# A change to a kernel

A Trainium2 kernel in raw Bass. Each change is traced through the code before it is run; then its result is given, and at the end why.

## The inputs

From the reference program:

~~~python
kernel_name = 'mk_adj_preln_d1_adj_r2_0b76ef'
_drawn_inputs = setup_inputs
def setup_inputs(seed: int=0):
    np.random.seed(seed)
    _w = jnp.asarray
    def _rec_inputs():
        import jax
        import jax.numpy as jnp
        _gk = jax.random.key(seed)
        x = -0.0005207 + 1.001 * jax.random.normal(jax.random.fold_in(_gk, 1), (4096, 128), jnp.float32)
        _w = (1.0 + jnp.arange(4096, dtype=jnp.float32)) ** (-0.5)
        _w = _w / _w.mean()
        _pij = jnp.clip(0.00195312 * _w[:, None] * _w[None, :], 0.0, 1.0)
        _a = jax.random.uniform(jax.random.fold_in(_gk, 2), (4096, 4096)) < _pij
        adj = _a.astype(jnp.int32)
        return (x, adj)
    x, adj = _rec_inputs()
    def _L0_gnn_setup():
        import jax, jax.numpy as jnp
        import numpy as np
        N, IN_DIM, OUT_DIM = (4096, 128, 128)
        NEG_INF = -1000000000.0
        key = jax.random.key(seed)
        k1, k2, k3, k4 = jax.random.split(key, 4)
        X = jax.random.normal(k1, (N, IN_DIM), dtype=jnp.float32)
        A = jax.random.randint(k2, (N, N), 0, 2).astype(jnp.int32)
        W_fc = jax.random.normal(k3, (IN_DIM, OUT_DIM), dtype=jnp.float32) * (1.0 / np.sqrt(IN_DIM))
        b_fc = jnp.zeros((OUT_DIM,), dtype=jnp.float32)
        w_att = jax.random.normal(k4, (2 * OUT_DIM,), dtype=jnp.float32) * (1.0 / np.sqrt(2 * OUT_DIM))
        b_att = jnp.zeros((), dtype=jnp.float32)
        return {'X': X, 'A': A, 'W_fc': W_fc, 'b_fc': b_fc, 'w_att': w_att, 'b_att': b_att}
    _L0_gnn_all = _L0_gnn_setup()
    _L0_gnn_in = {k: v for k, v in _L0_gnn_all.items() if k in ('W_fc', 'b_fc', 'w_att', 'b_att')}
    del _L0_gnn_all
    return {'x': x, 'adj': adj, 'L0_gnn_W_fc': _L0_gnn_in['W_fc'], 'L0_gnn_b_fc': _L0_gnn_in['b_fc'], 'L0_gnn_w_att': _L0_gnn_in['w_att'], 'L0_gnn_b_att': _L0_gnn_in['b_att']}
def setup_inputs(seed=0):
    import zlib
    import numpy as np
    out = dict(_drawn_inputs(seed))
    spreads = {'L0_gnn_b_fc': (0.0, 0.1)}
    factors = {}
    for name, (base, spread) in spreads.items():
        noise = np.random.default_rng([zlib.crc32(name.encode()), seed]).standard_normal(out[name].shape)
        drawn = base * np.exp(spread * noise) if base else spread * noise
        out[name] = jnp.asarray(drawn.astype(out[name].dtype))
    for name, factor in factors.items():
        out[name] = (out[name] * factor).astype(out[name].dtype)
    return out
~~~

## The kernel

This version passes the check below. Parts that the changes do not touch are left out, as marked.

~~~python
from contextlib import ExitStack
import concourse.bass as bass
from concourse import mybir
P = 128
BLOCK = 512
ALU = mybir.AluOpType
ACT = mybir.ActivationFunctionType
BF16 = mybir.dt.bfloat16
F32 = mybir.dt.float32
F32R = mybir.dt.float32r
I32 = mybir.dt.int32
AX_X = mybir.AxisListType.X
RMAX = bass.bass_isa.ReduceOp.max
# ... lines 14 to 26 stand in the diff
        step = 4 if width == 1 else 1
        out += [(g, t, step) for t in range(0, tiles, step)]
    return out
def gnn_kernel(nc, x, adj_0, adj_1, adj_2, adj, w_fc, w_fc_t, b_fc, w_att, a_att, b_att, out):
    N, D = x.shape
    T = N // P
# ... lines 33 to 38 stand in the diff
    COUNT = [sum(u[0] == g for u in UNITS) for g in range(len(GROUPS))]
    LAST = len(UNITS) - 1
    LAST_GROUP = len(GROUPS) - 1
    SPLITS = [(0, 1), (1, 2), (2, 4)] + [(t, t + PER) for t in range(PER, T, PER)]
    assert D == P and all(c % 2 == 0 for c in COUNT)
    def split_of(t):
        return next(i for i, (t0, t1) in enumerate(SPLITS) if t0 <= t < t1)
# ... lines 46 to 49 left out
    with ExitStack() as ctx:
        def sb(name, shape, dt):
            return ctx.enter_context(nc.sbuf_tensor(name, shape, dt))
        def sem(name):
            return ctx.enter_context(nc.semaphore(name))
        ring = sb("ring", [P, RING, 4 * BLOCK], I32)
        mask = sb("mask", [P, MASKS, 4 * BLOCK], F32R)
        mask_16 = mask[:].rearrange("p m n -> p (m n)").bitcast(BF16).rearrange("p (m n two) -> p m n two", m=MASKS, two=2)
        x_sb = sb("x_sb", [P, T, D], F32)
        relu = sb("relu", [P, T, D], F32)
        high = sb("high", [P, T, D], F32R)
        low = sb("low", [P, T, D], F32R)
        weighted = sb("weighted", [P, 2, PER * D], F32)
        high_bits = sb("high_bits", [P, 2, PER * D], I32)
        row_sum = weighted[:, 0, :].rearrange("p (t d) -> p t d", t=PER)
        ones_over_n = weighted[:, 1, 0:P]
        sums_T = sb("sums_T", [P, 4, BLOCK], F32)
        den_rows = sb("den_rows", [P, BLOCK], F32)
        w_cols = sb("w_cols", [P, T, 32], BF16)
        pick = sb("pick", [P, 4], F32)
        ones_col = sb("ones_col", [P, 1], F32)
        w_sb = sb("w_sb", [P, D], F32)
        w_T = sb("w_T", [P, D], F32)
        a_cols = sb("a_cols", [P, 2], F32)
# ... lines 74 to 83 stand in the diff
        neg_mean = sb("neg_mean", [P, T], F32)
        mean_diff = sb("mean_diff", [P, T], F32)
        var = sb("var", [P, T], F32)
        rstd = sb("rstd", [P, T], F32)
        minus_half_var = sb("minus_half_var", [P, T], F32)
        newton = sb("newton", [P, T], F32)
        seed = sb("seed", [P, T], I32)
        d_dot = sb("d_dot", [P, T], F32)
        d_raw = sb("d_raw", [P, T], F32)
# ... lines 93 to 109 stand in the diff
        wide = ring[:].rearrange("p r n -> p (r n)").rearrange("p (b j) -> p b j", j=N)
        gen_adj = wide[:, 0, :]
        gen_d = wide[:, 1, :].bitcast(F32)
        gen_score = wide[:, 2, :].bitcast(F32)
# ... lines 114 to 120 stand in the diff
        gen_inv_sum = sb("gen_inv_sum", [P, 1], F32)
        d_scratch = nc.dram_tensor("d_scratch", [P, T], F32)
# ... lines 123 to 130 stand in the diff
        ps_gen_sums = bank[:, 2, 0:P]
        ps_gen = bank[:, 3, 0:D]
# ... lines 133 to 144 stand in the diff
        v_in_psum = sem("v_in_psum")
        vector_chain = sem("vector_chain")
# ... lines 147 to 157 stand in the diff
        weighted_ready = sem("weighted_ready")
        high_bits_ready = sem("high_bits_ready")
        high_ready = sem("high_ready")
        low_ready = sem("low_ready")
        masks_ready = sem("masks_ready")
# ... lines 163 to 165 left out
        pairs_done = sem("pairs_done")
# ... lines 167 to 170 left out
        results_ready = sem("results_ready")
        last_results_ready = sem("last_results_ready")
        row_sum_ready = sem("row_sum_ready")
        mean_in_psum = sem("mean_in_psum")
        mean_wide_ready = sem("mean_wide_ready")
        mean_H_in_psum = sem("mean_H_in_psum")
        neg_min_ready = sem("neg_min_ready")
        neg_min_all_ready = sem("neg_min_all_ready")
        path_chosen = sem("path_chosen")
        out_stored = sem("out_stored")
# ... lines 181 to 187 left out
        gen_chain = sem("gen_chain")
# ... lines 189 to 195 left out
        gen_result_ready = sem("gen_result_ready")
        gen_out_stored = sem("gen_out_stored")
        x_v = x.rearrange("(p t) d -> p t d", p=P)
        out_v = out.rearrange("(p t) d -> p t d", p=P)
        adj_v = adj.rearrange("(p t) j -> p t j", p=P)
# ... lines 201 to 208 stand in the diff
                if n >= RING:
                    sp.wait_ge(masks_ready, n - RING + 1)
                if n < LAST:
                    cols = step * GROUPS[g][1] * BLOCK
                    sp.dma_start(ring[:, slot, 0:cols], adj_g[g][t0 // step]).then_inc(adj_landed[slot], 16)
                else:
# ... lines 215 to 220 stand in the diff
                sp.wait_ge(gen_d_ready, 1)
                sp.dma_start(d_scratch.ap(), d_logit[:]).then_inc(gen_d_stored, 16)
                sp.wait_ge(gen_d_stored, 16)
                sp.dma_start(gen_d, d_scratch.ap().rearrange("p t -> (p t)").partition_broadcast(P)).then_inc(gen_d_landed, 16)
                sp.wait_ge(out_stored, 16 * (BLOCKS - 1 + PER))
                with sp.Fori(0, T) as s:
                    sp.wait_ge(gen_tile_free, s + 1)
                    sp.dma_start(gen_adj, adj_v[:, bass.ds(s, 1), :].rearrange("p o j -> p (o j)")).then_inc(gen_rows_landed, 16)
                    sp.dma_start(gen_x[:], x_v[:, bass.ds(s, 1), :].rearrange("p o d -> p (o d)")).then_inc(gen_rows_landed, 16)
                    sp.wait_ge(gen_result_ready, s + 1)
                    sp.dma_start(out_v[:, bass.ds(s, 1), :].rearrange("p o d -> p (o d)"), gen_x[:]).then_inc(gen_out_stored, 16)
                    sp.wait_ge(gen_out_stored, s * 16 + 16)
                    sp.sem_inc(gen_tile_free, 1)
# ... lines 234 to 295 stand in the diff
                        act.wait_ge(products_done, b0)
                    nc.scalar.copy(sums_T[:, b, :], bank[:, b, :]).then_inc(sums_copied, 1)
                if g < LAST_GROUP:
                    act.wait_ge(pairs_done, pairs_before(g + 1))
# ... lines 300 to 306 stand in the diff
            act.wait_ge(out_stored, 16 * (BLOCKS - 1 + PER))
            act.wait_ge(path_chosen, 1)
            general = act.value_load(flag[0:1, 0:1], min_val=0, max_val=1)
            with act.If(general != 0):
                with act.Fori(0, T) as s:
                    act.wait_ge(gen_scores_ready, s + 1)
                    nc.scalar.activation(gen_prob, gen_score, ACT.Exp, bias=gen_neg_max[:],
                                         accum_out=gen_sum[:]).then_inc(gen_probs_ready, 1)
# ... lines 315 to 323 left out
        def _(dve):
            chain = [0]
            def link(ins):
                chain[0] += 1
                ins.then_inc(vector_chain, 1)
                dve.wait_ge(vector_chain, chain[0])
            def mask_unit(n):
                g, _, step = UNITS[n]
                cols = step * GROUPS[g][1] * BLOCK
                dve.wait_ge(adj_landed[n % RING], 16 * (n // RING + 1))
                if n >= MASKS:
# ... lines 335 to 344 stand in the diff
                dve.wait_ge(weighted_ready, u + 1)
                if u >= 2:
                    dve.wait_ge(high_ready, u - 1)
                nc.vector.tensor_scalar(high_bits[:, u % 2, 0:cols], weighted[:, u % 2, 0:cols].bitcast(I32), HIGH_BITS, None,
                                        ALU.bitwise_and).then_inc(high_bits_ready, 1)
                dve.wait_ge(high_bits_ready, u + 1)
                nc.vector.tensor_tensor(low[:, t0:t1, :].rearrange("p t d -> p (t d)"), weighted[:, u % 2, 0:cols],
                                        high_bits[:, u % 2, 0:cols].bitcast(F32), ALU.subtract).then_inc(low_ready, 1)
# ... lines 353 to 362 left out
            def result_of(g, b, done):
                b0, width = GROUPS[g]
                k = b0 + b
                for m in range(PER):
                    row = x_sb[:, k * PER + m, :]
                    col = slice(m * width + b, m * width + b + 1)
                    nc.vector.scalar_tensor_tensor(out=row, in0=mean_H[:], scalar=is_empty[:, col], in1=row,
                                                   op0=ALU.mult, op1=ALU.add).then_inc(vector_chain, 1)
                    chain[0] += 1
                dve.wait_ge(products_done, k + 1)
                dve.wait_ge(vector_chain, chain[0])
                for m in range(PER):
                    row = x_sb[:, k * PER + m, :]
                    col = slice(m * width + b, m * width + b + 1)
                    last = nc.vector.scalar_tensor_tensor(out=row, in0=bank[:, OUT_BANK + k % 2, m * D:(m + 1) * D],
                                                          scalar=inv_den[:, col], in1=row, op0=ALU.mult, op1=ALU.add)
                    if done is last_results_ready:
# ... lines 380 to 472 stand in the diff
                            t = local * PER + i
                            if local == 0:
                                last = nc.vector.tensor_scalar(row_sum[:, i, :], relu[:, t, :], rstd[:, t:t + 1], None, ALU.mult)
                            else:
                                last = nc.vector.scalar_tensor_tensor(out=row_sum[:, i, :], in0=relu[:, t, :], scalar=rstd[:, t:t + 1],
                                                                      in1=row_sum[:, i, :], op0=ALU.mult, op1=ALU.add)
                        link(last)
                    if local == CHUNKS:
# ... lines 481 to 483 left out
                        nc.vector.tensor_tensor(row_sum[:, 0, :], row_sum[:, 0, :], row_sum[:, 1, :], ALU.add).then_inc(row_sum_ready, 1)
                    if local == 12:
                        dve.wait_ge(mean_in_psum, 1)
                        nc.vector.tensor_copy(mean_wide[:], ps_mean).then_inc(mean_wide_ready, 1)
                    if local == 14:
                        dve.wait_ge(mean_H_in_psum, 1)
# ... lines 490 to 508 stand in the diff
            inverse_of(LAST_GROUP)
            result_of(LAST_GROUP, 0, last_results_ready)
            dve.wait_ge(path_chosen, 1)
            general = dve.value_load(flag[0:1, 0:1], min_val=0, max_val=1)
            with dve.If(general != 0):
# ... lines 514 to 519 left out
                for t in range(T):
                    last = nc.vector.scalar_tensor_tensor(out=low[:, t, :], in0=relu[:, t, :], scalar=1.0, in1=v_rows[:, 0, :],
                                                          op0=ALU.mult, op1=ALU.mult, accum_out=s_logit[:, t:t + 1])
                last.then_inc(gen_setup, 1)
                dve.wait_ge(gen_setup, 2)
                nc.vector.tensor_scalar(s_logit[:], s_logit[:], b_logits[:, 0:1], None, ALU.add).then_inc(gen_setup, 1)
                dve.wait_ge(gen_setup, 3)
                dve.wait_ge(gen_d_landed, 16)
# ... lines 528 to 534 stand in the diff
                                                   op0=ALU.is_gt, op1=ALU.mult).then_inc(gen_chain, 1)
                    dve.wait_ge(gen_chain, s * 6 + 2)
                    nc.vector.tensor_scalar(gen_score, gen_adj, 0.0, 1.0, ALU.is_gt, ALU.subtract).then_inc(gen_chain, 1)
                    dve.wait_ge(gen_chain, s * 6 + 3)
# ... lines 539 to 545 stand in the diff
                    dve.wait_ge(gen_chain, s * 6 + 6)
                    dve.wait_ge(gen_out_in_psum, s + 1)
                    nc.vector.scalar_tensor_tensor(out=gen_x[:], in0=ps_gen, scalar=gen_inv_sum[:], in1=gen_x[:],
                                                   op0=ALU.mult, op1=ALU.add).then_inc(gen_result_ready, 1)
            dve.end_ifs()
        @block.tensor
        def _(pe):
            pe.wait_ge(w_T_landed, 16)
# ... lines 554 to 564 stand in the diff
                if n < LAST:
                    pe.wait_ge(masks_ready, n + 1)
                for i in range(step):
                    t = t0 + i
                    if n == LAST:
# ... lines 570 to 580 left out
                    for b in range(width):
                        cols = slice((i * width + b) * BLOCK, (i * width + b + 1) * BLOCK)
                        last = nc.tensor.matmul(bank[:, b, :], low[:, t, :], mask[:, n % MASKS, cols],
                                                start=False, stop=(t == T - 1))
                        if t == T - 1:
                            last.then_inc(sums_done, 1)
            def denominators(first):
                g = UNITS[first][0]
# ... lines 589 to 596 stand in the diff
                        t = t0 + q // width
                        last = nc.tensor.matmul(bank[32 * q:32 * q + 32, DEN_BANK, :], w_cols[:, t, :],
                                                mask_16[:, n % MASKS, q * BLOCK:(q + 1) * BLOCK, 1],
                                                start=(n == FIRST[g]), stop=(n == FIRST[g] + COUNT[g] - 1),
                                                tile_position=(0, 32 * q))
# ... lines 602 to 613 left out
            def products(g, b):
# ... lines 615 to 618 left out
                for m in range(PER):
                    last = nc.tensor.matmul(bank[:, OUT_BANK + k % 2, m * D:(m + 1) * D],
                                            sums_T[:, b, m * P:(m + 1) * P], w_sb[:], start=True, stop=True)
                last.then_inc(products_done, 1)
            for n in range(0, LAST, 2):
                g = UNITS[n][0]
                sums(n)
# ... lines 626 to 647 stand in the diff
                        products(1, 2)
            products(LAST_GROUP, 0)
            den_columns(LAST_GROUP)
            pe.wait_ge(path_chosen, 1)
            general = pe.value_load(flag[0:1, 0:1], min_val=0, max_val=1)
# ... lines 653 to 675 left out
def kernel(x, adj, L0_gnn_W_fc, L0_gnn_b_fc, L0_gnn_w_att, L0_gnn_b_att):
# ... lines 677 to 681 left out
    a, b_att = np.asarray(L0_gnn_w_att), np.asarray(L0_gnn_b_att)
    n, d = x.shape
    tiles = n // P
    adj_t = adj.reshape(P, tiles, P, tiles).transpose(3, 2, 1, 0).reshape(tiles, P, n)
    parts = {}
    for g, (b0, width) in enumerate(GROUPS):
        step = 4 if width == 1 else 1
# ... lines 689 to 695 left out
    ins = [nc.dram_tensor(k, v.shape, mybir.dt.from_np(v.dtype), kind="ExternalInput").ap() for k, v in arrays.items()]
# ... lines 697 to 699 left out
~~~

## The check

Each version is built for the chip and then run in the instruction-level simulator with its race detector on. The run must end, and the outputs must be finite and agree with the reference within bounds. A version can fail by a data race, a semaphore race, a deadlock, NaN or inf, wrong values, a read of memory that it has not written, or a refusal by the build. The simulator fills memory that was never written with NaN and refuses most reads of bytes that still belong to an earlier tile.

## Change 1, to the kernel above

~~~diff
--- before.py
+++ after.py
@@ -14,13 +14,14 @@
 NEG_INF = -1.0e9
 EPS = 1.0e-5
 TINY = 1.0e-30
-MAX_SPREAD = 40.0
+MAX_SPREAD = 60.0
 LOWEST_SCORE = -9.0e8
 HALF_NORM = 5.7
 HIGH_BITS = -4096
 GROUPS = [(0, 4), (4, 3), (7, 1)]
 RING = 10
 MASKS = 4
+STAGES = [(0, 4), (4, 16), (16, 32)]
 def units_of(tiles):
     out = []
     for g, (_, width) in enumerate(GROUPS):
@@ -33,6 +34,7 @@
     BLOCKS = N // BLOCK
     PER = BLOCK // P
     CHUNKS = T // PER
+    STAGE_OF = [next(k for k, (t0, t1) in enumerate(STAGES) if t0 <= t < t1) for t in range(T)]
     adj_g = [adj_0, adj_1, adj_2]
     UNITS = units_of(T)
     FIRST = [min(n for n, u in enumerate(UNITS) if u[0] == g) for g in range(len(GROUPS))]
@@ -74,10 +76,13 @@
         a_wide = sb("a_wide", [P, 2, P], F32)
         v_rows = sb("v_rows", [P, 2, D], F32)
         product = sb("product", [P, D], F32)
-        b_row = sb("b_row", [P, D], F32)
-        a_row = sb("a_row", [P, 2, D], F32)
+        line = sb("line", [1, 3 * D + 1], F32)
+        lines = sb("lines", [P, 3 * D + 1], F32)
+        b_row = lines[:, 0:D]
+        a_row = lines[:, D:3 * D].rearrange("p (c d) -> p c d", c=2)
+        b_att_col = lines[:, 3 * D:3 * D + 1]
         ident = sb("ident", [P, P], F32)
-        minus_ones = sb("minus_ones", [1, P], F32)
+        ones_row = sb("ones_row", [1, P], F32)
         mean_wide = sb("mean_wide", [P, P], F32)
         mean_H = sb("mean_H", [P, D], F32)
         stats = sb("stats", [P, T, 6], F32)
@@ -93,17 +98,15 @@
         w_j = sb("w_j", [P, T], F32)
         w_rest = sb("w_rest", [P, T], F32)
         w_over_std = sb("w_over_std", [P, T], F32)
-        d_max = sb("d_max", [P, 1], F32)
-        d_top = sb("d_top", [1, 1], F32)
-        minus_D = sb("minus_D", [P, 1], F32)
+        dst_square = sb("dst_square", [P, 1], F32)
+        minus_bound = sb("minus_bound", [P, 1], F32)
         den = sb("den", [P, 16], F32)
         is_empty = sb("is_empty", [P, 16], F32)
         inv_den = sb("inv_den", [P, 16], F32)
         neg_min = sb("neg_min", [P, 1], F32)
         neg_min_all = sb("neg_min_all", [P, 1], F32)
-        ab_prod = sb("ab_prod", [P, 2, D], F32)
+        ab_prod = a_wide[:]
         b_logits = sb("b_logits", [P, 2], F32)
-        b_att_col = sb("b_att_col", [P, 1], F32)
         v_square = sb("v_square", [P, 1], F32)
         fits = sb("fits", [P, 2], F32)
         flag = sb("flag", [P, 1], I32)
@@ -114,7 +117,7 @@
         gen_prob = wide[:, 3, :].bitcast(F32)
         d_logit = sb("d_logit", [P, T], F32)
         s_logit = sb("s_logit", [P, T], F32)
-        gen_x = sb("gen_x", [P, D], F32)
+        gen_x = mean_wide
         gen_sums_T = sums_T[:, 0, 0:P]
         gen_neg_max = sb("gen_neg_max", [P, 1], F32)
         gen_sum = sb("gen_sum", [P, 1], F32)
@@ -123,8 +126,7 @@
         bank = ctx.enter_context(nc.psum_tensor("bank", [P, 8, BLOCK], F32))
         DEN_BANK, OUT_BANK, SMALL_BANK = 4, 5, 7
         ps_v = bank[:, 5, 0:2 * D]
-        ps_d_max = bank[0:1, 6, 0:P]
-        ps_minus_D = bank[:, 6, P:P + 1]
+        ps_lines = bank[:, 6, 0:3 * D + 1]
         ps_mean = bank[:, 7, P:2 * P]
         ps_mean_H = bank[:, 7, 2 * P:3 * P]
         ps_transposed = [bank[:, i, :] for i in range(2)]
@@ -133,12 +135,12 @@
         w_T_landed = sem("w_T_landed")
         a_cols_landed = sem("a_cols_landed")
         w_landed = sem("w_landed")
-        b_landed = sem("b_landed")
-        att_landed = sem("att_landed")
-        x_landed = [sem(f"x_landed{k}") for k in range(CHUNKS)]
+        line_landed = sem("line_landed")
+        x_landed = [sem(f"x_landed{k}") for k in range(len(STAGES))]
         adj_landed = [sem(f"adj_landed{c}") for c in range(RING)]
         last_landed = [sem(f"last_landed{i}") for i in range(4)]
         cleared = sem("cleared")
+        ones_ready = sem("ones_ready")
         pick_set = sem("pick_set")
         constants_ready = sem("constants_ready")
         a_wide_ready = sem("a_wide_ready")
@@ -147,11 +149,10 @@
         pool_chain = sem("pool_chain")
         means_ready = sem("means_ready")
         relu_ready = sem("relu_ready")
-        d_max_ready = sem("d_max_ready")
-        d_max_row_ready = sem("d_max_row_ready")
-        d_top_ready = sem("d_top_ready")
-        D_in_psum = sem("D_in_psum")
-        D_ready = sem("D_ready")
+        v_rows_ready = sem("v_rows_ready")
+        lines_in_psum = sem("lines_in_psum")
+        lines_ready = sem("lines_ready")
+        d_ready = sem("d_ready")
         w_ready = sem("w_ready")
         w_over_std_ready = sem("w_over_std_ready")
         w_cols_ready = sem("w_cols_ready")
@@ -201,8 +202,8 @@
         block = ctx.enter_context(nc.Block())
         @block.sync
         def _(sp):
-            for k in range(CHUNKS):
-                tiles = slice(k * PER, (k + 1) * PER)
+            for k in range(2):
+                tiles = slice(*STAGES[k])
                 sp.dma_start(x_sb[:, tiles, :], x_v[:, tiles, :]).then_inc(x_landed[k], 16)
             for n, (g, t0, step) in enumerate(UNITS):
                 slot = n % RING
@@ -215,6 +216,17 @@
                     for i in range(step):
                         cols = slice(i * BLOCK, (i + 1) * BLOCK)
                         sp.dma_start(ring[:, slot, cols], adj_g[g][t0 // step][:, cols]).then_inc(last_landed[i], 16)
+                if n == 2:
+                    tiles = slice(*STAGES[2])
+                    sp.dma_start(x_sb[:, tiles, :], x_v[:, tiles, :]).then_inc(x_landed[2], 16)
+            for k in range(BLOCKS - 1):
+                sp.wait_ge(results_ready, k + 1)
+                rows = slice(k * PER, (k + 1) * PER)
+                sp.dma_start(out_v[:, rows, :], x_sb[:, rows, :]).then_inc(out_stored, 16)
+            for m in range(1, PER, 2):
+                row = (BLOCKS - 1) * PER + m
+                sp.wait_ge(last_results_ready, m + 1)
+                sp.dma_start(out_v[:, row, :], x_sb[:, row, :]).then_inc(out_stored, 16)
             sp.wait_ge(path_chosen, 1)
             general = sp.value_load(flag[0:1, 0:1], min_val=0, max_val=1)
             with sp.If(general != 0):
@@ -234,62 +246,73 @@
             sp.end_ifs()
         @block.gpsimd
         def _(pool):
+            nc.gpsimd.memset(ones_row[:], 1.0).then_inc(ones_ready, 1)
             nc.gpsimd.memset(ident[:], 0.0).then_inc(cleared, 1)
             nc.gpsimd.memset(pick[:], 0.0).then_inc(cleared, 1)
             nc.gpsimd.memset(ones_col[:], 1.0).then_inc(cleared, 1)
-            nc.gpsimd.memset(minus_ones[:], -1.0).then_inc(cleared, 1)
             nc.gpsimd.memset(w_cols[:].rearrange("p t c -> p (t c)").bitcast(F32), 0.0).then_inc(cleared, 1)
-            pool.wait_ge(cleared, 5)
+            pool.wait_ge(a_cols_landed, 16)
+            nc.gpsimd.tensor_copy(a_wide[:], a_cols[:].unsqueeze(2).to_broadcast([P, 2, P])).then_inc(a_wide_ready, 1)
+            pool.wait_ge(a_wide_ready, 1)
+            pool.wait_ge(cleared, 4)
             for q in range(4):
                 nc.gpsimd.memset(pick[32 * q:32 * q + 32, q:q + 1], 1.0).then_inc(pick_set, 1)
             pool.wait_ge(pick_set, 4)
             nc.gpsimd.affine_select(out=ident[:], in_=ident[:], compare_op=ALU.not_equal, fill=1.0, base=0,
                                     pattern=[[-1, P]], channel_multiplier=1).then_inc(constants_ready, 1)
-            pool.wait_ge(w_ready, 1)
-            nc.gpsimd.tensor_copy(w_cols[:, :, 0], w_j[:]).then_inc(pool_chain, 1)
-            pool.wait_ge(pool_chain, 1)
-            nc.gpsimd.tensor_tensor(w_rest[:], w_j[:], w_cols[:, :, 0], ALU.subtract).then_inc(pool_chain, 1)
-            pool.wait_ge(pool_chain, 2)
-            nc.gpsimd.tensor_copy(w_cols[:, :, 1], w_rest[:]).then_inc(pool_chain, 1)
-            pool.wait_ge(pool_chain, 3)
-            nc.gpsimd.tensor_tensor(w_cols[:, :, 2], w_rest[:], w_cols[:, :, 1], ALU.subtract).then_inc(w_cols_ready, 1)
+            for k, (t0, t1) in enumerate(STAGES):
+                tiles = slice(t0, t1)
+                pool.wait_ge(w_ready, k + 1)
+                nc.gpsimd.tensor_copy(w_cols[:, tiles, 0], w_j[:, tiles]).then_inc(pool_chain, 1)
+                pool.wait_ge(pool_chain, 3 * k + 1)
+                nc.gpsimd.tensor_tensor(w_rest[:, tiles], w_j[:, tiles], w_cols[:, tiles, 0], ALU.subtract).then_inc(pool_chain, 1)
+                pool.wait_ge(pool_chain, 3 * k + 2)
+                nc.gpsimd.tensor_copy(w_cols[:, tiles, 1], w_rest[:, tiles]).then_inc(pool_chain, 1)
+                pool.wait_ge(pool_chain, 3 * k + 3)
+                nc.gpsimd.tensor_tensor(w_cols[:, tiles, 2], w_rest[:, tiles], w_cols[:, tiles, 1], ALU.subtract).then_inc(w_cols_ready, 1)
             pool.wait_ge(neg_min_ready, 1)
             nc.gpsimd.partition_all_reduce(neg_min_all[:], neg_min[:], P, RMAX).then_inc(neg_min_all_ready, 1)
         @block.scalar
         def _(act):
             act.dma_start(w_T[:], w_fc_t).then_inc(w_T_landed, 16)
             act.dma_start(a_cols[:], a_att).then_inc(a_cols_landed, 16)
+            act.dma_start(line[:, 0:D], b_fc.unsqueeze(0)).then_inc(line_landed, 16)
+            act.dma_start(line[:, D:3 * D], w_att.unsqueeze(0)).then_inc(line_landed, 16)
+            act.dma_start(line[:, 3 * D:3 * D + 1], b_att.unsqueeze(0)).then_inc(line_landed, 16)
             act.dma_start(w_sb[:], w_fc).then_inc(w_landed, 16)
-            act.dma_start(b_row[:], b_fc.partition_broadcast(P)).then_inc(b_landed, 16)
-            act.dma_start(a_row[:].rearrange("p c d -> p (c d)"), w_att.partition_broadcast(P)).then_inc(att_landed, 16)
-            act.dma_start(b_att_col[:], b_att.partition_broadcast(P)).then_inc(att_landed, 16)
-            for t in range(T):
-                if t % (2 * PER) == 0:
-                    act.wait_ge(means_ready, t // (2 * PER) + 1)
-                nc.scalar.activation(relu[:, t, :], x_sb[:, t, :], ACT.Relu, bias=neg_mean[:, t:t + 1]).then_inc(relu_ready, 1)
-            act.wait_ge(D_ready, 1)
-            nc.scalar.activation(w_j[:], d_raw[:], ACT.Exp, bias=minus_D[:]).then_inc(w_ready, 1)
-            act.wait_ge(w_over_std_ready, 1)
-            for u in range(len(SPLITS) + 1):
-                if u < len(SPLITS):
-                    t0, t1 = SPLITS[u]
-                    if u >= 2:
-                        act.wait_ge(low_ready, u - 1)
-                    for t in range(t0, t1):
-                        at = slice((t - t0) * D, (t - t0 + 1) * D)
-                        last = nc.scalar.activation(weighted[:, u % 2, at], relu[:, t, :], ACT.Copy, scale=w_over_std[:, t:t + 1])
-                    last.then_inc(weighted_ready, 1)
-                if u >= 1:
-                    t0, t1 = SPLITS[u - 1]
-                    act.wait_ge(high_bits_ready, u)
-                    nc.scalar.copy(high[:, t0:t1, :].rearrange("p t d -> p (t d)"),
-                                   high_bits[:, (u - 1) % 2, 0:(t1 - t0) * D].bitcast(F32)).then_inc(high_ready, 1)
+            def weigh(u):
+                t0, t1 = SPLITS[u]
+                if u >= 2:
+                    act.wait_ge(low_ready, u - 1)
+                for t in range(t0, t1):
+                    at = slice((t - t0) * D, (t - t0 + 1) * D)
+                    last = nc.scalar.activation(weighted[:, u % 2, at], relu[:, t, :], ACT.Copy, scale=w_over_std[:, t:t + 1])
+                last.then_inc(weighted_ready, 1)
+            def take_high(u):
+                t0, t1 = SPLITS[u]
+                act.wait_ge(high_bits_ready, u + 1)
+                nc.scalar.copy(high[:, t0:t1, :].rearrange("p t d -> p (t d)"),
+                               high_bits[:, u % 2, 0:(t1 - t0) * D].bitcast(F32)).then_inc(high_ready, 1)
+            for k, (t0, t1) in enumerate(STAGES):
+                act.wait_ge(means_ready, k + 1)
+                for t in range(t0, t1):
+                    nc.scalar.activation(relu[:, t, :], x_sb[:, t, :], ACT.Relu, bias=neg_mean[:, t:t + 1]).then_inc(relu_ready, 1)
+                if k == 0:
+                    act.wait_ge(v_in_psum, 1)
+                    nc.scalar.copy(v_rows[:].rearrange("p c d -> p (c d)"), ps_v).then_inc(v_rows_ready, 1)
+                act.wait_ge(d_ready, k + 1)
+                nc.scalar.activation(w_j[:, t0:t1], d_raw[:, t0:t1], ACT.Exp, bias=minus_bound[:]).then_inc(w_ready, 1)
+                act.wait_ge(w_over_std_ready, k + 1)
+                first, after = split_of(t0), split_of(t1 - 1) + 1
+                for u in range(first, after):
+                    weigh(u)
+                    if u > first:
+                        take_high(u - 1)
+                take_high(after - 1)
+                if k == 0:
+                    act.wait_ge(lines_in_psum, 1)
+                    nc.scalar.copy(lines[:], ps_lines).then_inc(lines_ready, 1)
             for g, (b0, width) in enumerate(GROUPS):
-                if g > 0:
-                    for k in range(b0 - GROUPS[g - 1][1], b0):
-                        act.wait_ge(results_ready, k + 1)
-                        rows = slice(k * PER, (k + 1) * PER)
-                        act.dma_start(out_v[:, rows, :], x_sb[:, rows, :]).then_inc(out_stored, 16)
                 for b in range(width):
                     act.wait_ge(sums_done, banks_before(g) + b + 1)
                     if g > 0:
@@ -300,7 +323,7 @@
                     if g > 0:
                         act.wait_ge(den_in_psum, g)
                     nc.scalar.copy(den_rows[:], bank[:, DEN_BANK, :]).then_inc(den_rows_ready, 1)
-            for m in range(PER):
+            for m in range(0, PER, 2):
                 row = (BLOCKS - 1) * PER + m
                 act.wait_ge(last_results_ready, m + 1)
                 act.dma_start(out_v[:, row, :], x_sb[:, row, :]).then_inc(out_stored, 16)
@@ -335,10 +358,71 @@
                     dve.wait_ge(pairs_done, (n - MASKS) // 2 + 1)
                 nc.vector.tensor_scalar(mask[:, n % MASKS, 0:cols], ring[:, n % RING, 0:cols], 0.0, None,
                                         ALU.is_gt).then_inc(masks_ready, 1)
-            def mask_quarter(i):
+            def mask_quarter(n, i):
                 cols = slice(i * BLOCK, (i + 1) * BLOCK)
-                dve.wait_ge(adj_landed[0], 16)
-                return nc.vector.tensor_scalar(mask[:, 0, cols], ring[:, 0, cols], 0.0, None, ALU.is_gt)
+                if i == 0:
+                    dve.wait_ge(adj_landed[n % RING], 16)
+                    if n >= MASKS:
+                        dve.wait_ge(pairs_done, (n - MASKS) // 2 + 1)
+                last = nc.vector.tensor_scalar(mask[:, n % MASKS, cols], ring[:, n % RING, cols], 0.0, None, ALU.is_gt)
+                if i == 3:
+                    last.then_inc(masks_ready, 1)
+            def stats_of(t):
+                if t in (STAGES[1][0], STAGES[2][0]):
+                    dve.wait_ge(x_landed[STAGE_OF[t]], 16)
+                return nc.vector.bn_stats(stats[:, t, :], x_sb[:, t, :])
+            def dot_of(t):
+                if t == 0:
+                    dve.wait_ge(v_rows_ready, 1)
+                dve.wait_ge(relu_ready, t + 1)
+                return nc.vector.scalar_tensor_tensor(out=low[:, t, :], in0=relu[:, t, :], scalar=1.0, in1=v_rows[:, 1, :],
+                                                      op0=ALU.mult, op1=ALU.mult, accum_out=d_dot[:, t:t + 1])
+            def moments(k, last_stats):
+                tiles = slice(*STAGES[k])
+                link(last_stats)
+                nc.vector.tensor_tensor(mean_diff[:, tiles], stats[:, tiles, 4], stats[:, tiles, 1], ALU.subtract)
+                nc.vector.tensor_tensor(var[:, tiles], stats[:, tiles, 2], stats[:, tiles, 5], ALU.add)
+                link(nc.vector.tensor_tensor(neg_mean[:, tiles], stats[:, tiles, 4], stats[:, tiles, 1], ALU.add))
+                nc.vector.scalar_tensor_tensor(out=mean_diff[:, tiles], in0=mean_diff[:, tiles], scalar=0.25, in1=mean_diff[:, tiles],
+                                               op0=ALU.mult, op1=ALU.mult)
+                nc.vector.tensor_scalar(var[:, tiles], var[:, tiles], 1.0 / D, EPS, ALU.mult, ALU.add)
+                link(nc.vector.tensor_scalar(neg_mean[:, tiles], neg_mean[:, tiles], -0.5, None, ALU.mult))
+                dve.sem_inc(means_ready, 1)
+                link(nc.vector.tensor_tensor(var[:, tiles], var[:, tiles], mean_diff[:, tiles], ALU.add))
+                nc.vector.tensor_scalar(minus_half_var[:, tiles], var[:, tiles], -0.5, None, ALU.mult)
+                link(nc.vector.tensor_scalar(seed[:, tiles], var[:, tiles].bitcast(I32), 1, None, ALU.logical_shift_right))
+                link(nc.vector.tensor_scalar(rstd[:, tiles].bitcast(I32), seed[:, tiles], -1.0, float(0x5F3759DF), ALU.mult, ALU.add))
+                for i in range(9):
+                    if i % 3 == 0:
+                        step = nc.vector.tensor_tensor(newton[:, tiles], rstd[:, tiles], rstd[:, tiles], ALU.mult)
+                    elif i % 3 == 1:
+                        step = nc.vector.tensor_tensor(newton[:, tiles], newton[:, tiles], minus_half_var[:, tiles], ALU.mult)
+                    else:
+                        step = nc.vector.scalar_tensor_tensor(out=rstd[:, tiles], in0=newton[:, tiles], scalar=1.5, in1=rstd[:, tiles],
+                                                              op0=ALU.add, op1=ALU.mult)
+                    chain[0] += 1
+                    step.then_inc(vector_chain, 1)
+                    if k == 0 and i < 6:
+                        stats_of(STAGES[1][0] + i)
+                    elif k == 0 and i == 6:
+                        dve.wait_ge(v_rows_ready, 1)
+                        nc.vector.scalar_tensor_tensor(out=product[:], in0=v_rows[:, 1, :], scalar=0.0, in1=v_rows[:, 1, :],
+                                                       op0=ALU.max, op1=ALU.mult, accum_out=dst_square[:])
+                    elif k == 0:
+                        dot_of(i - 7)
+                    elif k == 1 and i < 8:
+                        mask_quarter(2 + i // 4, i % 4)
+                    elif k == 2 and i < 8:
+                        mask_quarter(9 + i // 4, i % 4)
+                    dve.wait_ge(vector_chain, chain[0])
+            def scores(k, last_dot):
+                tiles = slice(*STAGES[k])
+                link(last_dot)
+                nc.vector.tensor_tensor(d_raw[:, tiles], d_dot[:, tiles], rstd[:, tiles], ALU.mult).then_inc(d_ready, 1)
+            def row_weights(k):
+                tiles = slice(*STAGES[k])
+                dve.wait_ge(w_ready, k + 1)
+                nc.vector.tensor_tensor(w_over_std[:, tiles], w_j[:, tiles], rstd[:, tiles], ALU.mult).then_inc(w_over_std_ready, 1)
             def split(u):
                 t0, t1 = SPLITS[u]
                 cols = (t1 - t0) * D
@@ -380,93 +464,68 @@
                         last.then_inc(done, 1)
                 if done is results_ready:
                     last.then_inc(done, 1)
-            for k in range(CHUNKS):
-                dve.wait_ge(x_landed[k], 16)
-                for t in range(k * PER, (k + 1) * PER):
-                    last = nc.vector.bn_stats(stats[:, t, :], x_sb[:, t, :])
-                if k % 2 == 1:
-                    link(last)
-                    tiles = slice((k - 1) * PER, (k + 1) * PER)
-                    link(nc.vector.tensor_tensor(neg_mean[:, tiles], stats[:, tiles, 4], stats[:, tiles, 1], ALU.add))
-                    link(nc.vector.tensor_scalar(neg_mean[:, tiles], neg_mean[:, tiles], -0.5, None, ALU.mult))
-                    dve.sem_inc(means_ready, 1)
-                if k == 1:
-                    dve.wait_ge(a_cols_landed, 16)
-                    nc.vector.tensor_copy(a_wide[:], a_cols[:].unsqueeze(2).to_broadcast([P, 2, P])).then_inc(a_wide_ready, 1)
-            link(nc.vector.tensor_tensor(mean_diff[:], stats[:, :, 4], stats[:, :, 1], ALU.subtract))
-            link(nc.vector.tensor_tensor(var[:], stats[:, :, 2], stats[:, :, 5], ALU.add))
-            link(nc.vector.scalar_tensor_tensor(out=mean_diff[:], in0=mean_diff[:], scalar=0.25, in1=mean_diff[:],
-                                                op0=ALU.mult, op1=ALU.mult))
-            link(nc.vector.tensor_scalar(var[:], var[:], 1.0 / D, EPS, ALU.mult, ALU.add))
-            link(nc.vector.tensor_tensor(var[:], var[:], mean_diff[:], ALU.add))
-            link(nc.vector.tensor_scalar(seed[:], var[:].bitcast(I32), 1, None, ALU.logical_shift_right))
-            link(nc.vector.tensor_scalar(rstd[:].bitcast(I32), seed[:], -1.0, float(0x5F3759DF),
-                                         ALU.mult, ALU.add))
-            link(nc.vector.tensor_scalar(minus_half_var[:], var[:], -0.5, None, ALU.mult))
-            for i in range(3):
-                link(nc.vector.tensor_tensor(newton[:], rstd[:], rstd[:], ALU.mult))
-                link(nc.vector.tensor_tensor(newton[:], newton[:], minus_half_var[:], ALU.mult))
-                link(nc.vector.scalar_tensor_tensor(out=rstd[:], in0=newton[:], scalar=1.5, in1=rstd[:],
-                                                    op0=ALU.add, op1=ALU.mult))
-            dve.wait_ge(v_in_psum, 1)
-            link(nc.vector.tensor_copy(v_rows[:].rearrange("p c d -> p (c d)"), ps_v))
-            for t in range(T):
-                dve.wait_ge(relu_ready, t + 1)
-                last = nc.vector.scalar_tensor_tensor(out=low[:, t, :], in0=relu[:, t, :], scalar=1.0, in1=v_rows[:, 1, :],
-                                                      op0=ALU.mult, op1=ALU.mult, accum_out=d_dot[:, t:t + 1])
-            link(last)
-            link(nc.vector.tensor_tensor(d_raw[:], d_dot[:], rstd[:], ALU.mult))
-            nc.vector.reduce_max(d_max[:], d_raw[:], AX_X).then_inc(d_max_ready, 1)
-            mask_quarter(0)
-            dve.wait_ge(d_max_row_ready, 1)
-            nc.vector.reduce_max(d_top[:], ps_d_max, AX_X).then_inc(d_top_ready, 1)
-            mask_quarter(1)
-            dve.wait_ge(D_in_psum, 1)
-            nc.vector.tensor_copy(minus_D[:], ps_minus_D).then_inc(D_ready, 1)
-            mask_quarter(2)
-            dve.wait_ge(w_ready, 1)
-            nc.vector.tensor_tensor(w_over_std[:], w_j[:], rstd[:], ALU.mult).then_inc(w_over_std_ready, 1)
-            mask_quarter(3).then_inc(masks_ready, 1)
+            dve.wait_ge(x_landed[0], 16)
+            for t in range(0, 4):
+                last = stats_of(t)
+            moments(0, last)
+            nc.vector.tensor_scalar(minus_bound[:], dst_square[:], -HALF_NORM, -HALF_NORM, ALU.mult, ALU.add)
+            for t in range(2, 4):
+                last = dot_of(t)
+            scores(0, last)
+            mask_quarter(0, 0)
+            row_weights(0)
+            for i in range(1, 4):
+                mask_quarter(0, i)
             split(0)
             split(1)
             mask_unit(1)
+            for t in range(10, 16):
+                last = stats_of(t)
             split(2)
-            mask_unit(2)
+            moments(1, last)
+            for t in range(4, 16):
+                last = dot_of(t)
+            scores(1, last)
+            mask_unit(4)
+            row_weights(1)
             split(3)
-            mask_unit(3)
-            for n in range(MASKS, LAST):
+            mask_unit(5)
+            split(4)
+            mask_unit(6)
+            split(5)
+            for n in range(7, 9):
+                mask_unit(n)
+                for t in range(16 + 8 * (n - 7), 24 + 8 * (n - 7)):
+                    last = stats_of(t)
+            moments(2, last)
+            for n in range(11, 15):
+                mask_unit(n)
+                for t in range(16 + 4 * (n - 11), 20 + 4 * (n - 11)):
+                    last = dot_of(t)
+            scores(2, last)
+            mask_unit(15)
+            row_weights(2)
+            for u in range(6, 10):
+                split(u)
+                mask_unit(10 + u)
+            for n in range(20, LAST):
                 g = UNITS[n][0]
                 local = n - FIRST[g]
                 mask_unit(n)
-                if n < len(SPLITS):
-                    split(n)
-                if n == 11:
+                if n == 20:
                     nc.vector.tensor_reduce(neg_min[:], d_raw[:], AX_X, ALU.min, negate=True).then_inc(neg_min_ready, 1)
-                if n == 12:
-                    dve.wait_ge(att_landed, 32)
-                    dve.wait_ge(b_landed, 16)
+                if n == 21:
+                    dve.wait_ge(lines_ready, 1)
                     for i in range(2):
-                        last = nc.vector.tensor_tensor(ab_prod[:, i, :], a_row[:, i, :], b_row[:], ALU.mult)
+                        last = nc.vector.tensor_tensor(ab_prod[:, i, :], a_row[:, i, :], b_row, ALU.mult)
                     link(last)
-                    link(nc.vector.tensor_reduce(b_logits[:], ab_prod[:], AX_X, ALU.add))
-                if n == 13:
+                    link(nc.vector.tensor_reduce(b_logits[:], ab_prod, AX_X, ALU.add))
+                if n == 22:
                     link(nc.vector.tensor_tensor(product[:], v_rows[:, 0, :], v_rows[:, 0, :], ALU.mult))
                     link(nc.vector.tensor_reduce(v_square[:], product[:], AX_X, ALU.add))
-                if n in range(14, 14 + CHUNKS):
-                    rows = x_sb[:, (n - 14) * PER:(n - 13) * PER, :]
-                    link(nc.vector.tensor_tensor(rows, rows, b_row[:].unsqueeze(1).to_broadcast([P, PER, D]), ALU.add))
-                if n == 25:
-                    dve.wait_ge(neg_min_all_ready, 1)
-                    link(nc.vector.tensor_scalar(fits[:, 0:1], neg_min_all[:], minus_D[:], MAX_SPREAD,
-                                                 ALU.subtract, ALU.is_le))
-                    link(nc.vector.tensor_tensor(fits[:, 1:2], b_logits[:, 0:1], b_logits[:, 1:2], ALU.add))
-                    link(nc.vector.tensor_scalar(fits[:, 1:2], fits[:, 1:2], b_att_col[:], neg_min_all[:],
-                                                 ALU.add, ALU.subtract))
-                    link(nc.vector.tensor_scalar(v_square[:], v_square[:], -HALF_NORM, -HALF_NORM, ALU.mult, ALU.add))
-                    link(nc.vector.tensor_tensor(fits[:, 1:2], fits[:, 1:2], v_square[:], ALU.add))
-                    link(nc.vector.scalar_tensor_tensor(out=fits[:, 0:1], in0=fits[:, 1:2], scalar=LOWEST_SCORE,
-                                                        in1=fits[:, 0:1], op0=ALU.is_ge, op1=ALU.mult))
-                    nc.vector.tensor_scalar(flag[:], fits[:, 0:1], 0.0, None, ALU.is_equal).then_inc(path_chosen, 1)
+                if n in range(23, 23 + CHUNKS):
+                    rows = x_sb[:, (n - 23) * PER:(n - 22) * PER, :]
+                    link(nc.vector.tensor_tensor(rows, rows, b_row.unsqueeze(1).to_broadcast([P, PER, D]), ALU.add))
                 if g == 1:
                     if local < CHUNKS:
                         for i in range(PER):
@@ -490,19 +549,29 @@
                         link(nc.vector.tensor_copy(mean_H[:], ps_mean_H))
                     if local in (16, 18, 20, 22):
                         result_of(0, (local - 16) // 2, results_ready)
+                    if local == 26:
+                        dve.wait_ge(neg_min_all_ready, 1)
+                        link(nc.vector.tensor_scalar(fits[:, 0:1], neg_min_all[:], minus_bound[:], MAX_SPREAD,
+                                                     ALU.subtract, ALU.is_le))
+                        link(nc.vector.tensor_tensor(fits[:, 1:2], b_logits[:, 0:1], b_logits[:, 1:2], ALU.add))
+                        link(nc.vector.tensor_scalar(fits[:, 1:2], fits[:, 1:2], b_att_col, neg_min_all[:],
+                                                     ALU.add, ALU.subtract))
+                        link(nc.vector.tensor_scalar(v_square[:], v_square[:], -HALF_NORM, -HALF_NORM, ALU.mult, ALU.add))
+                        link(nc.vector.tensor_tensor(fits[:, 1:2], fits[:, 1:2], v_square[:], ALU.add))
+                        link(nc.vector.scalar_tensor_tensor(out=fits[:, 0:1], in0=fits[:, 1:2], scalar=LOWEST_SCORE,
+                                                            in1=fits[:, 0:1], op0=ALU.is_ge, op1=ALU.mult))
+                        nc.vector.tensor_scalar(flag[:], fits[:, 0:1], 0.0, None, ALU.is_equal).then_inc(path_chosen, 1)
                 if g == 2:
-                    if local == 4:
+                    if local == 3:
                         inverse_of(1)
-                    if local == 6:
-                        result_of(1, 0, results_ready)
-                        result_of(1, 1, results_ready)
+                    if local in (4, 5, 6):
+                        result_of(1, local - 4, results_ready)
             dve.wait_ge(pairs_done, (LAST - MASKS) // 2 + 1)
             for i in range(PER):
                 cols = slice(i * BLOCK, (i + 1) * BLOCK)
                 dve.wait_ge(last_landed[i], 16)
                 nc.vector.tensor_scalar(mask[:, LAST % MASKS, cols], ring[:, LAST % RING, cols], 0.0, None,
                                         ALU.is_gt).then_inc(last_masks_ready, 1)
-            result_of(1, 2, results_ready)
             dve.wait_ge(pairs_done, (LAST + 1) // 2)
             dve.wait_ge(den_in_psum, LAST_GROUP)
             nc.vector.tensor_copy(den_rows[:], bank[:, DEN_BANK, :]).then_inc(den_rows_ready, 1)
@@ -528,7 +597,7 @@
                 dve.sem_inc(gen_tile_free, 1)
                 with dve.Fori(0, T) as s:
                     dve.wait_ge(gen_rows_landed, s * 32 + 32)
-                    nc.vector.tensor_scalar(gen_score, gen_d, s_logit[:, bass.ds(s, 1)], b_att_col[:],
+                    nc.vector.tensor_scalar(gen_score, gen_d, s_logit[:, bass.ds(s, 1)], b_att_col,
                                             ALU.add, ALU.add).then_inc(gen_chain, 1)
                     dve.wait_ge(gen_chain, s * 6 + 1)
                     nc.vector.scalar_tensor_tensor(out=gen_prob, in0=gen_adj, scalar=0.0, in1=gen_score,
@@ -539,7 +608,7 @@
                     nc.vector.scalar_tensor_tensor(out=gen_score, in0=gen_score, scalar=-NEG_INF, in1=gen_prob,
                                                    op0=ALU.mult, op1=ALU.add).then_inc(gen_chain, 1)
                     dve.wait_ge(gen_chain, s * 6 + 4)
-                    nc.vector.tensor_tensor(gen_x[:], gen_x[:], b_row[:], ALU.add).then_inc(gen_chain, 1)
+                    nc.vector.tensor_tensor(gen_x[:], gen_x[:], b_row, ALU.add).then_inc(gen_chain, 1)
                     nc.vector.tensor_reduce(gen_neg_max[:], gen_score, AX_X, ALU.max, negate=True).then_inc(gen_scores_ready, 1)
                     dve.wait_ge(gen_probs_ready, s + 1)
                     nc.vector.reciprocal(gen_inv_sum[:], gen_sum[:]).then_inc(gen_chain, 1)
@@ -554,11 +623,9 @@
             pe.wait_ge(a_wide_ready, 1)
             nc.tensor.matmul(ps_v[:, 0:D], a_wide[:, 0, :], w_T[:], start=True, stop=True)
             nc.tensor.matmul(ps_v[:, D:2 * D], a_wide[:, 1, :], w_T[:], start=True, stop=True).then_inc(v_in_psum, 1)
-            pe.wait_ge(constants_ready, 1)
-            pe.wait_ge(d_max_ready, 1)
-            nc.tensor.transpose(ps_d_max, d_max[:], ident[:]).then_inc(d_max_row_ready, 1)
-            pe.wait_ge(d_top_ready, 1)
-            nc.tensor.matmul(ps_minus_D, minus_ones[:], d_top[:], start=True, stop=True).then_inc(D_in_psum, 1)
+            pe.wait_ge(ones_ready, 1)
+            pe.wait_ge(line_landed, 48)
+            nc.tensor.matmul(ps_lines, ones_row[:], line[:], start=True, stop=True).then_inc(lines_in_psum, 1)
             def sums(n):
                 g, t0, step = UNITS[n]
                 width = GROUPS[g][1]
@@ -589,8 +656,10 @@
                 width = GROUPS[g][1]
                 if first == FIRST[g] and g > 0:
                     pe.wait_ge(den_rows_ready, g)
+                if g == 0:
+                    pe.wait_ge(w_cols_ready, STAGE_OF[UNITS[first][1]] + 1)
                 if first == 0:
-                    pe.wait_ge(w_cols_ready, 1)
+                    pe.wait_ge(lines_ready, 1)
                 for n in (first, first + 1):
                     _, t0, step = UNITS[n]
                     for q in range(width * step):
@@ -626,22 +695,22 @@
                 sums(n + 1)
                 denominators(n)
                 local = n - FIRST[g]
-                if g == 1 and local == 8:
-                    pe.wait_ge(row_sum_ready, 1)
-                    nc.tensor.matmul(ps_mean, row_sum[:, 0, :], ones_over_n, start=True, stop=True).then_inc(mean_in_psum, 1)
-                if g == 1 and local == 10:
-                    pe.wait_ge(mean_wide_ready, 1)
-                    nc.tensor.matmul(ps_mean_H, mean_wide[:], w_sb[:], start=True, stop=True).then_inc(mean_H_in_psum, 1)
                 if g == 1:
                     if local == 0:
+                        pe.wait_ge(constants_ready, 1)
                         pe.wait_ge(w_landed, 16)
                         den_columns(0)
+                    if local == 8:
+                        pe.wait_ge(row_sum_ready, 1)
+                        nc.tensor.matmul(ps_mean, row_sum[:, 0, :], ones_over_n, start=True, stop=True).then_inc(mean_in_psum, 1)
+                    if local == 10:
+                        pe.wait_ge(mean_wide_ready, 1)
+                        nc.tensor.matmul(ps_mean_H, mean_wide[:], w_sb[:], start=True, stop=True).then_inc(mean_H_in_psum, 1)
                     if local in (12, 14, 16, 18):
                         products(0, (local - 12) // 2)
                 if g == 2:
                     if local == 0:
                         den_columns(1)
-                    if local == 2:
                         products(1, 0)
                         products(1, 1)
                     if local == 4:
~~~

### Trace

1. Hunks in order.
   - Constants: MAX_SPREAD 60, STAGES (0,4), (4,16), (16,32), STAGE_OF.
   - Buffers: `line` [1,385] and `lines` [P,385] replace b_row, a_row and b_att_col. ab_prod aliases a_wide and gen_x aliases mean_wide. dst_square and minus_bound replace d_max, d_top and minus_D.
   - PSUM: ps_lines in bank 6.
   - Semaphores: line_landed, ones_ready, v_rows_ready, lines_in_psum, lines_ready, d_ready; three x_landed.
   - SP: x in stages, output stores moved here.
   - Pool: a_wide copy, w_cols by stage.
   - ACT: weigh/take_high by stage, v_rows and lines copies.
   - DVE: mask_quarter(n, i), stats_of, dot_of, moments, scores, row_weights, new order of units.
   - PE: lines matmul, waits by stage, products(1, 0/1) earlier.

2. Constants. The shift is now `minus_bound = -5.7*dst_square - 5.7`. dst_square sums max(v,0)*v. The dot product uses relu, which is nonnegative, so only positive parts of v can raise it. 5.7(s+1) is at least 11.4·sqrt(s), and a normalised row of 128 has norm at most about 11.32, so the bound holds. With s near 0.25 the shift is near -7, so exp neither overflows nor vanishes.

3. Is dst_square complete when minus_bound reads it? It is issued at i=6 of moments(0). The steps at i=7 and i=8 increment vector_chain later on the same in-order engine and are waited for. minus_bound reaches ACT through d_ready, on a later DVE instruction. Closed.

4. Aliases. ab_prod overwrites a_wide at n=21. PE's reads of a_wide precede v_in_psum, then ACT's v_rows_ready, which DVE waits for in moments(0). gen_x is mean_wide: its last PE read precedes mean_H_in_psum, awaited by DVE at local 14, and the general path starts after path_chosen at local 26. Both close.

5. ps_lines is 385 fp32 columns, inside one bank of 512. Its operands have one partition and come from ones_row (ones_ready) and line (three DMAs, `wait_ge(line_landed, 48)`). ACT reads bank 6 after lines_in_psum. PE's products reach bank 6 only after `pe.wait_ge(lines_ready, 1)` in denominators(0). ps_v in bank 5 is likewise read before v_rows_ready. No bank conflict there.

6. Pool by stage: pool_chain reaches 3k+1, 3k+2, 3k+3, and w_cols_ready reaches k+1. PE waits `STAGE_OF[UNITS[first][1]] + 1`: first=0 gives 1, first=4 gives 2, first=16 gives 3. Stage edges are even, so a pair never straddles. Closed.

7. Does ACT against DVE deadlock? Stage 0 has splits 0 to 2, stage 1 has 3 to 5, stage 2 has 6 to 9. take_high(2) needs high_bits_ready 3, from split(2), which DVE issues without any pairs_done wait. lines_ready follows it, so pair 0 can run. mask_unit(4) needs pairs_done 1. Unit 8 needs 3, so units 4 and 5, tiles in split 3, already issued. Unit 14 needs 6, units 10 and 11, tiles in split 4. Unit 16 needs 7, tiles 12 and 13 in split 5. Unit 20 needs 9, tiles 16 and 17 in split 6. No cycle.

8. The order of masks_ready increments: unit 0 by quarters, unit 1, units 2 and 3 in moments(1), 4, 5, 6, 7, 8, units 9 and 10 in moments(2), 11 to 15, 16 to 19, then 20 on. Each unit before the last increments once and in order. Closed.

9. Ring slots against landings. SP sends unit n into slot n%10 and adds 16 to `adj_landed[slot]`. Unit 0 brings adj_landed[0] to 16; unit 10 brings it to 32. mask_unit waits `16 * (n // RING + 1)`, 32 for unit 10. mask_quarter instead has `dve.wait_ge(adj_landed[n % RING], 16)`. For n=0, 2, 3 and 9 the quotient is 0, so 16 is right. In moments(2), `mask_quarter(9 + i // 4, i % 4)` for i=4 to 7 gives n=10: slot 0, wait 16. That was met by unit 0 long before.

10. Does anything else order unit 10's load before those reads? SP starts it after `masks_ready` reaches 1, so it writes ring[:, 0, :] in full (4·512 int32). DVE's other waits near it are adj_landed[9] (unit 9), pairs_done 3 and 4, x_landed[2] and vector_chain. None is raised by unit 10's DMA. SP issues unit 10 after unit 9, so unit 9's landing says nothing of unit 10; the Trainium skill's DMA page says that DMAs are not ordered by queue and only the full completion count shows landing. So DVE's four reads of slot 0 and the DMA write of the same bytes are unordered.

11. On the slow side the reads would take unit 0's adjacency, giving wrong values; on the fast side the values are right. The detector judges order rather than luck. The next use of slot 0, unit 20, waits 48, but that wait comes after unit 10's reads and cannot order them. The wait itself is met by unit 0's increments alone, so the fault lies in the memory accesses.

12. Remaining places. out_stored totals 7 + 2 + 2 = 11 increments of 16, as `BLOCKS - 1 + PER` asks. result_of(1, 2) at local 6 needs products_done 7, issued by PE at local 4 of group 2. x_landed waits fall at t=4 and t=16. These close. Space hardly moves: the new rows replace b_row, a_row, ab_prod and gen_x.

13. Forecast: the unit 10 quarters read ring slot 0 with a wait one lap too low, unordered with that unit's DMA on every schedule. A data race is expected first; wrong values would only be its consequence.

Verdict before the run: it fails with a data race (chance of passing: 4 in 100).

### Result

The version failed with a data race.

~~~text
RaceCondition: Single-core race (core 0)
READ(ring) without proper synchronization with prior op WRITE(ring) that updates adj_landed0 to 32, but this READ only waited on adj_landed0 >= 16. The prior op is SDMA packets on HWDGE queue of SP (qSPDynamicHW) engines 0,1,2,3,4,5,6,7,8,9,10,11,12,13,14,15 (#13 on engine 0).
Prior Instruction I-66 :  SP DMACopy wait:S[masks_ready]>=1 out=[dt.int32@ring_set:[[20480, 128], [1, 2048]]] in=[dt.int32@adj_0_set+2621440:[[2048, 128], [1, 2048]]] queue=qSPDynamicHW mode=Copy oob_is_err=True cce_op=AluOpType.bypass single_packet=False ant_dge_precooked=True  update:S[adj_landed0]+=16
Current Instruction I-760 : DVE TensorScalarPtr wait:S[pairs_done]>=4 out=[dt.float32r@mask_set+4096:[[8192, 128], [1, 512]]] in=[dt.int32@ring_set:[[20480, 128], [1, 512]], 0] op0=AluOpType.is_gt reverse0=False op1=AluOpType.bypass reverse1=False apply_transpose=False is_tensor_scalar_addr=False is_scalar_tensor_tensor=False is_tensor_tensor_scan=False negate_second_output=False 
~~~

## Trying a fix

Steps 9 and 10 found this fault: the message's READ(ring) I-760 is unit 10's `mask_quarter` in `moments(2)`, which relies on `adj_landed0` >= 16, while I-66, unit 10's load, raises it to 32. The wait needs `mask_unit`'s lap term; units 0, 2, 3 and 9 keep 16.

~~~diff
--- before.py
+++ after.py
@@ -362,5 +362,5 @@
                 cols = slice(i * BLOCK, (i + 1) * BLOCK)
                 if i == 0:
-                    dve.wait_ge(adj_landed[n % RING], 16)
+                    dve.wait_ge(adj_landed[n % RING], 16 * (n // RING + 1))
                     if n >= MASKS:
                         dve.wait_ge(pairs_done, (n - MASKS) // 2 + 1)
~~~

Unit 10 now waits for 32 on `adj_landed[0]`, the full count of both loads into slot 0; the other quartered units wait as before. The load itself needs only `masks_ready` 1, long since given, so no cycle arises. No buffer or count changes. The remaining risk is a second fault that the race hid, in the moved stores, the aliases or the later general path. Chance of passing: 85 in 100.

The patched version passed the check.

The run confirms, in the simulator only and not on a chip, that `16 * (n // RING + 1)` cures the fault and that the rest of the change passes with it. The wait adds no order beyond what unit 10's read needs and gives up no part of the change. The other printed waits on `adj_landed`, in `mask_unit`, already carry the lap term. The stale values of step 11 were not run.

## Why change 1 failed

Before the change `mask_quarter` served unit 0 alone, for which 16 was right, and unit 10 went through `mask_unit`, whose wait carries the lap term. The deciding rule, from the Trainium skill's DMA page, is that only the full completion increment shows that a DMA's data has landed; here unit 0's increment does not show unit 10's data. By that page a chip could be harmed too: a read before that count may see stale bytes, here unit 0's adjacency or a mixture.

The trace in hindsight. The forecast was right, and for the real cause. Steps 9 and 10 decided it, and both hold: slot 0, wait 16 against 32, and no other wait that unit 10's DMA raises.

The patched version keeps the rest of the change and passes, so for the simulator its run also agrees with the findings on deadlock (step 7), the `ab_prod` alias (step 4) and bank 6 (step 5).

To carry over. When a helper written for the first use of a ring slot is called with later units, recompute its DMA wait for each unit passed: where each use of a slot is filled by one DMA that adds 16, the wait is 16 for every use so far, so the second use needs 32.
